# A change to a kernel

A Trainium2 kernel in raw Bass. Each change is traced through the code before it is run; then its result is given, and at the end why.

## The inputs

The reference program's inputs, by name, type and shape:

~~~text
L0_attn_x: float32 [2, 2048, 128]
L0_attn_W_in: float32 [512, 128]
L0_attn_conv_w: float32 [256, 1, 4]
L0_attn_conv_b: float32 [256]
L0_attn_W_x: float32 [96, 256]
L0_attn_W_dt: float32 [256, 64]
L0_attn_b_dt: float32 [256]
L0_attn_A_log: float32 [256, 16]
L0_attn_W_out: float32 [128, 256]
L0_ffn_Wg: float32 [8, 128, 512]
L0_ffn_Wu: float32 [8, 128, 512]
L0_ffn_Wd: float32 [8, 512, 128]
L0_c: float32 [2, 128]
L0_wmod: float32 [128, 768]
~~~

## The kernel

This version passes the check below. Parts that the changes do not touch are left out, as marked.

~~~python
from contextlib import ExitStack
import concourse.bass as bass
from concourse import mybir
F32 = mybir.dt.float32
F32R = mybir.dt.float32r
ALU = mybir.AluOpType
ACT = mybir.ActivationFunctionType
P = 128
B, S, H = 2, 2048, 128
D, N, R, K = 256, 16, 64, 4
NE, F = 8, 512
L = 512
NC = B * S // L
CB = S // L
HALVES = D // P
PAIRS = N // 2
UNITS = PAIRS * HALVES
TB = L // P
FB = F // P
NB = NE * FB
PARTS = 4
BLOCKS = NB // PARTS
SLOTS = 8
EPS = 1e-5
EXP_LN = "natural_log_exp_and_others"
MISC_PRE, MISC_POST = 6, 4
MISC = MISC_PRE + MISC_POST
def is_first(c):
    return isinstance(c, int) and c == 0
def build(nc, x, w_in, cols_in, w_x, w_dt, a_log, w_out, w_gu, w_d, c_t, w_mod, out, bc_dram):
    with ExitStack() as ctx:
        def sb(name, shape, dt=F32):
            return ctx.enter_context(nc.sbuf_tensor(name, shape, dt))
        def bank(name):
            return ctx.enter_context(nc.psum_tensor(name, [P, 512], F32))
        def sem(name):
            return ctx.enter_context(nc.semaphore(name))
        gu_hi = sb("gu_hi", [P, NE, 2, F], F32R)
        gu_lo = sb("gu_lo", [P, NE, 2, F], F32R)
        wd = sb("wd", [P, NB, H])
        w_in_sb = sb("w_in_sb", [P, 2 * D])
        w_x_sb = sb("w_x_sb", [P, HALVES, R + 2 * N])
        w_dt_sb = sb("w_dt_sb", [R, D])
        w_out_sb = sb("w_out_sb", [P, HALVES, H])
        w_out_ga = sb("w_out_ga", [P, B, HALVES, H])
        cols = sb("cols", [P, HALVES, K + 2])
        a_neg = sb("a_neg", [P, HALVES, N])
        ident = sb("ident", [P, P])
        c_sb = sb("c_sb", [P, B])
        sc = sb("sc", [P, B])
        sc_wide = sb("sc_wide", [P, B, P])
        mod_sb = sb("mod_sb", [P, B, 6])
        ga_row = sb("ga_row", [P, B, H])
        ga_sign = sb("ga_sign", [P, B, H])
        gb_sign = sb("gb_sign", [P, B])
        minus_half = sb("minus_half", [P, TB])
        tok_z = sb("tok_z", [P, 2, L])
        tok, tok2 = (tok_z[:, k].rearrange("p (t h) -> p t h", t=TB) for k in range(2))
        ln_in = sb("ln_in", [P, 2, TB, 6])
        ln_mv = sb("ln_mv", [P, 2, TB, 2])
        ln_ve = sb("ln_ve", [P, 2, TB])
        ln_rstd = sb("ln_rstd", [P, 2, TB])
        h1 = sb("h1", [P, L])
        xs_ext = sb("xs_ext", [P, K - 1 + L])
        halo = sb("halo", [P, CB + 1, HALVES, K - 1])
        xc = sb("xc", [P, HALVES, L])
        x_dbl = sb("x_dbl", [P, L])
        log_part = sb("log_part", [P, HALVES, L])
        delta = sb("delta", [P, HALVES, L])
        du = sb("du", [P, HALVES, L])
        ring = sb("ring", [P, SLOTS, 2, L])
# ... lines 72 to 75 left out
        gate = sb("gate", [P, HALVES, L])
        x1 = sb("x1", [P, 2, TB, H])
        h2 = sb("h2", [P, L])
        h2_hi = sb("h2_hi", [P, L], F32R)
        h2_lo = sb("h2_lo", [P, L], F32R)
        p_tile = sb("p_tile", [P, BLOCKS, L])
        f_t = xs_ext[:, 0:L]
        g_bank = [bank("g0"), bank("g1")]
        u_bank = [bank("u0"), bank("u1")]
        acc = bank("acc")
        dbu_bank = [bank("dbu0"), bank("dbu1")]
        misc = bank("misc")
        small_in, gu_in, wd_in = sem("small_in"), sem("gu_in"), sem("wd_in")
        dve_set, act_set, pe_set, pool_set = sem("dve_set"), sem("act_set"), sem("pe_set"), sem("pool_set")
# ... lines 90 to 98 left out
        h1_ready, xs_ready, halo_in, conv_step, conv_done, xc_ready = (
            sem("h1_ready"), sem("xs_ready"), sem("halo_in"), sem("conv_step"), sem("conv_done"), sem("xc_ready"))
        xdbl_ready, z_ready, sp_step, sp_ready, delta_ready, du_ready = (
            sem("xdbl_ready"), sem("z_ready"), sem("sp_step"), sem("sp_ready"), sem("delta_ready"), sem("du_ready"))
        exp_done, dbu_done, scan_step, scan_done, pool_step, unit_reduced = (
            sem("exp_done"), sem("dbu_done"), sem("scan_step"), sem("scan_done"), sem("pool_step"), sem("unit_reduced"))
        gate_ready, r_ready, x1_ready, h2_full, h2_step, h2_ready = (
            sem("gate_ready"), sem("r_ready"), sem("x1_ready"), sem("h2_full"), sem("h2_step"), sem("h2_ready"))
# ... lines 107 to 109 left out
        def chunk_rows(t, c):
            return t[bass.ts(c, P), :]
        def misc_pre(i, k):
            return k if isinstance(i, int) and i < 0 else MISC_PRE + MISC * i + 2 + k
        def misc_post(i, k):
            last = 0 if isinstance(i, int) and i == NC - 1 else MISC_PRE
            return MISC_PRE + MISC * i + k + (last if k >= 2 else 0)
        block = ctx.enter_context(nc.Block())
        @block.sync
        def _(sp):
            def load_x(c):
                if not is_first(c):
                    sp.wait_ge(delta_ready, HALVES * c)
                sp.dma_start(tok_z[:, 0], chunk_rows(x, c)).then_inc(x_loaded, 16)
            def load_residual(c, stored):
                if stored is not None:
                    sp.wait_ge(out_stored, stored)
                sp.dma_start(x1[:, c % 2].rearrange("p t h -> p (t h)"), chunk_rows(x, c)).then_inc(xres_loaded, 16)
            def store_bc(c):
                sp.wait_ge(xdbl_ready, c + 1)
                sp.dma_start(bc_dram[bass.ts(c, 2 * N), :], x_dbl[R:R + 2 * N, :]).then_inc(bc_stored, 16)
            def load_pair(c, j):
                if j == 0:
                    sp.wait_ge(bc_stored, 16 * (c + 1))
                    sp.sem_inc(bc_seen, 1)
                def rows(first):
                    return bc_dram[bass.ds(2 * N * c + first + 2 * j, 2), :].partition_broadcast(P)
                if not (is_first(c) and j < 2):
                    sp.wait_ge(dbu_done, 2 * N * c + 4 * (j - 1))
                sp.dma_start(b_tile[:, j % 2], rows(0)).then_inc(b_loaded[j % 2], 16)
                if not (is_first(c) and j < 4):
                    sp.wait_ge(unit_reduced, UNITS * c + 2 * (j - 3))
                sp.dma_start(c_tile[:, j % 4], rows(N)).then_inc(c_loaded[j % 4], 16)
            def store_out(c):
                sp.wait_ge(out_ready, c + 1)
                sp.dma_start(chunk_rows(out, c), x1[:, c % 2].rearrange("p t h -> p (t h)")).then_inc(out_stored, 16)
            load_x(0)
            for dst, src in ((c_sb, c_t), (w_in_sb, w_in), (cols, cols_in), (w_x_sb, w_x), (w_dt_sb, w_dt),
                             (a_neg, a_log), (w_out_sb, w_out)):
                sp.dma_start(dst[:], src).then_inc(small_in, 16)
            sp.dma_start(b_tile[:].rearrange("p a b l -> p (a b l)")[:, 0:6 * H], w_mod).then_inc(small_in, 16)
            for e in range(NE):
                sp.dma_start(ring[:, e], w_gu[:, e]).then_inc(gu_in, 16)
                sp.wait_ge(gu_in, 16 * (e + 1))
            load_residual(0, None)
            sp.dma_start(wd[:], w_d).then_inc(wd_in, 16)
            store_bc(0)
            sp.wait_ge(pe_set, 2)
            load_pair(0, 0)
            load_pair(0, 1)
            def body(i, pre=True, late=True):
                if pre:
                    load_x(i + 1)
                load_pair(i, 2)
                load_pair(i, 3)
                if late:
                    store_out(i - 2)
                    load_residual(i, 16 * (i - 1))
                load_pair(i, 4)
                load_pair(i, 5)
                if pre:
                    store_bc(i + 1)
                load_pair(i, 6)
                load_pair(i, 7)
                if pre:
                    load_pair(i + 1, 0)
                    load_pair(i + 1, 1)
# ... lines 177 to 183 left out
            store_out(NC - 1)
            sp.wait_ge(out_stored, 16 * NC)
            sp.wait_ge(bc_stored, 16 * NC)
        @block.tensor
        def _(pe):
            def use_misc(k):
                if not is_first(k):
                    pe.wait_ge(misc_drained, k)
            def turn(dst, src, s_done):
                for t in range(TB):
                    last = nc.tensor.transpose(dst(t), src(t), ident[:])
                last.then_inc(s_done, 1)
            def pre_turn(c, k):
                use_misc(k)
                pe.wait_ge(xn_ready[0], c + 1)
                turn(lambda t: misc[:, t * P:(t + 1) * P], lambda t: tok[:, t, :], misc_filled)
            def in_proj(c, k, block_):
                use_misc(k)
                pe.wait_ge(h1_ready, c + 1)
                nc.tensor.matmul(misc[:], w_in_sb[:, block_ * P:(block_ + 1) * P], h1[:], start=True,
                                 stop=True).then_inc(misc_filled, 1)
            def x_proj(c, k):
                use_misc(k)
                pe.wait_ge(xc_ready, 2 * c + 2)
                for hf in range(HALVES):
                    last = nc.tensor.matmul(misc[0:R + 2 * N, :], w_x_sb[:, hf, :], xc[:, hf, :],
                                            start=(hf == 0), stop=(hf == 1))
                last.then_inc(misc_filled, 1)
            def dt_proj(c, k, hf):
                use_misc(k)
                pe.wait_ge(xdbl_ready, c + 1)
                nc.tensor.matmul(misc[:], w_dt_sb[:, hf * P:(hf + 1) * P], x_dbl[0:R, :], start=True,
                                 stop=True).then_inc(misc_filled, 1)
            def out_proj(c, k):
                use_misc(k)
                pe.wait_ge(r_ready, 2 * c + 2)
                for t in range(TB):
                    for hf in range(HALVES):
                        r_t = gate[:, hf, :].rearrange("p (q t) -> p t q", t=TB)[:, t, :]
                        last = nc.tensor.matmul(misc[:, t * P:(t + 1) * P], r_t, w_out_ga[:, c // CB, hf, :],
                                                start=(hf == 0), stop=(hf == 1))
                last.then_inc(misc_filled, 1)
            def post_turn(c, k):
                use_misc(k)
                pe.wait_ge(xn_ready[1], c + 1)
                turn(lambda t: misc[:, t * P:(t + 1) * P], lambda t: tok2[:, t, :], misc_filled)
# ... lines 230 to 240 left out
            def down(c, b):
                pe.wait_ge(p_ready, NB * c + b + 1)
                last = nc.tensor.matmul(acc[:], wd[:, b, :], p_tile[:, b % BLOCKS, :], start=(b == 0),
                                        stop=(b == NB - 1))
                if b == NB - 1:
                    last.then_inc(acc_ready, 1)
            def ffn_tail(c):
                pe.wait_ge(ft_ready, c + 1)
                turn(lambda t: acc[:, t * P:(t + 1) * P],
                     lambda t: f_t.rearrange("p (q t) -> p t q", t=TB)[:, t, :], ft_turned)
            pe.wait_ge(small_in, 16 * 8)
            pe.wait_ge(act_set, 1)
            w_mod_sb = b_tile[:].rearrange("p a b l -> p (a b l)")[:, 0:6 * H]
# ... lines 254 to 256 left out
            last.then_inc(pe_set, 1)
            pe.wait_ge(dve_set, 4)
            for b in range(B):
                last = nc.tensor.matmul(u_bank[0][:, b * H:(b + 1) * H], sc_wide[:, b, :],
# ... lines 261 to 266 left out
            x_proj(0, 3)
            dt_proj(0, 4, 0)
            dt_proj(0, 5, 1)
            def body(i, pre=True, ffn=True):
                tasks = {}
                tasks[0, -1] = lambda: in_proj(i, misc_post(i, 0), 2)
                tasks[0, 1] = lambda: in_proj(i, misc_post(i, 1), 3)
                if pre:
                    tasks[0, 9] = lambda: pre_turn(i + 1, misc_pre(i, 0))
                    tasks[0, 11] = lambda: in_proj(i + 1, misc_pre(i, 1), 0)
                    tasks[0, 14] = lambda: in_proj(i + 1, misc_pre(i, 2), 1)
                    tasks[1, 3] = lambda: x_proj(i + 1, misc_pre(i, 3))
                    tasks[1, 6] = lambda: dt_proj(i + 1, misc_pre(i, 4), 0)
                    tasks[1, 8] = lambda: dt_proj(i + 1, misc_pre(i, 5), 1)
                tasks[3, 5] = lambda: out_proj(i, misc_post(i, 2))
                tasks[3, 15] = lambda: post_turn(i, misc_post(i, 3))
                for part in range(PARTS):
                    for k in range(-1, 2 * BLOCKS):
                        if ffn and k >= 0:
                            (gate_up if k < BLOCKS else down)(i - 1, part * BLOCKS + k % BLOCKS)
                        if (part, k) in tasks:
                            tasks[part, k]()
                if ffn:
                    ffn_tail(i - 1)
# ... lines 291 to 301 left out
        def _(act):
            def turned(c, k, which, dst, s_done):
                act.wait_ge(misc_filled, k + 1)
                b = c // CB
                nc.scalar.activation(dst[:].rearrange("p (q t) -> p t q", t=TB),
                                     misc[:].rearrange("p (t q) -> p t q", t=TB), ACT.Identity,
                                     scale=mod_sb[:, b, which + 1:which + 2],
                                     bias=mod_sb[:, b, which:which + 1]).then_inc(s_done, 1)
                act.wait_ge(s_done, c + 1)
                act.sem_inc(misc_drained, 1)
            def pre_h(c, k):
                turned(c, k, 0, h1, h1_ready)
            def post_h(c, k):
                if not is_first(c):
                    act.wait_ge(h2_ready, c)
                turned(c, k, 3, h2, h2_full)
            def take_xs(c, k, hf):
                act.wait_ge(misc_filled, k + 1)
                if not (is_first(c) and hf == 0):
                    act.wait_ge(conv_done, HALVES * c + hf)
                nc.scalar.activation(xs_ext[:, K - 1:], misc[:], ACT.Copy).then_inc(xs_ready, 1)
                act.wait_ge(xs_ready, HALVES * c + hf + 1)
                act.sem_inc(misc_drained, 1)
            def silu_xc(c, hf):
                act.wait_ge(conv_done, HALVES * c + hf + 1)
                nc.scalar.activation(xc[:, hf, :], xc[:, hf, :], ACT.Silu).then_inc(xc_ready, 1)
            def take_xdbl(c, k):
                act.wait_ge(misc_filled, k + 1)
                if not is_first(c):
                    act.wait_ge(bc_stored, 16 * c)
                nc.scalar.activation(x_dbl[0:R + 2 * N, :], misc[0:R + 2 * N, :], ACT.Copy).then_inc(xdbl_ready, 1)
                act.wait_ge(xdbl_ready, c + 1)
                act.sem_inc(misc_drained, 1)
            def take_z(c, k, hf):
                act.wait_ge(misc_filled, k + 1)
                bias = cols[:, hf, K + 1:K + 2]
                nc.scalar.activation(tok_z[:, hf, :], misc[:], ACT.Identity, bias=bias)
                if not is_first(c):
                    act.wait_ge(delta_ready, HALVES * c)
                nc.scalar.activation(log_part[:, hf, :], misc[:], ACT.Abs, bias=bias).then_inc(z_ready, 1)
                act.wait_ge(z_ready, HALVES * c + hf + 1)
                act.sem_inc(misc_drained, 1)
            def softplus(c):
                act.wait_ge(z_ready, HALVES * (c + 1))
                for hf in range(HALVES):
                    nc.scalar.activation(log_part[:, hf, :], log_part[:, hf, :], ACT.Exp, scale=-1.0).then_inc(sp_step, 1)
                for hf in range(HALVES):
                    act.wait_ge(sp_step, HALVES * c + hf + 1)
                    nc.scalar.activation(log_part[:, hf, :], log_part[:, hf, :], ACT.Ln, bias=1.0).then_inc(sp_ready, 1)
            def exps(c, j):
                for hf in range(HALVES):
                    u = HALVES * j + hf
                    act.wait_ge(delta_ready, HALVES * c + HALVES)
                    if is_first(c) and u < SLOTS:
                        act.wait_ge(lo_done, u + 1)
                    else:
                        act.wait_ge(unit_reduced, UNITS * c + u - SLOTS + 1)
                    for m in range(2):
                        n = 2 * j + m
                        last = nc.scalar.activation(ring[:, u % SLOTS, m, :], delta[:, hf, :], ACT.Exp,
                                                    scale=a_neg[:, hf, n:n + 1])
                    last.then_inc(exp_done, 1)
            def silu_gate(c, k, hf):
                act.wait_ge(misc_filled, k + 1)
                nc.scalar.activation(gate[:, hf, :], misc[:], ACT.Silu).then_inc(gate_ready, 1)
                act.wait_ge(gate_ready, HALVES * c + hf + 1)
                act.sem_inc(misc_drained, 1)
            def silu_g(c, b):
                act.wait_ge(g_ready, NB * c + b + 1)
                nc.scalar.activation(p_tile[:, b % BLOCKS, :], g_bank[b % 2][:], ACT.Silu).then_inc(silu_done, 1)
            def ffn_out(c):
                act.wait_ge(acc_ready, c + 1)
                nc.scalar.activation(f_t, acc[:], ACT.Identity, scale=mod_sb[:, c // CB, 5:6]).then_inc(ft_ready, 1)
            act.wait_ge(small_in, 16 * 8)
            nc.scalar.activation(sc[:], c_sb[:], ACT.Silu).then_inc(act_set, 1)
            nc.scalar.activation(a_neg[:], a_neg[:], ACT.Exp).then_inc(act_set, 1)
            act.wait_ge(act_set, 2)
            nc.scalar.activation(a_neg[:], a_neg[:], ACT.Copy, scale=-1.0).then_inc(act_set, 1)
            for e in range(NE):
                act.wait_ge(gu_in, 16 * (e + 1))
                nc.scalar.activation(gu_hi[:, e], ring[:, e], ACT.Copy).then_inc(hi_done, 1)
            act.wait_ge(dve_set, 10)
            act.wait_ge(act_set, 3)
            pre_h(0, 0)
# ... lines 386 to 396 left out
            def body(i, pre=True, ffn=True):
                for part in range(PARTS):
                    if part < 3 or pre:
                        nc.scalar.preload_act_table_set(EXP_LN)
                    if part < 3:
                        exps(i, 2 * part + 2)
                        exps(i, 2 * part + 3)
                        if part == 2 and pre:
                            softplus(i + 1)
                    elif pre:
                        exps(i + 1, 0)
                        exps(i + 1, 1)
                    nc.scalar.preload_act_table(ACT.Silu)
                    if part == 0:
                        silu_gate(i, misc_post(i, 0), 0)
                    if part == 1 and pre:
                        silu_xc(i + 1, 0)
                        silu_xc(i + 1, 1)
                    for k in range(BLOCKS):
                        if ffn:
                            silu_g(i - 1, part * BLOCKS + k)
                        if part == 0 and k == 1:
                            silu_gate(i, misc_post(i, 1), 1)
                        if part == 1 and pre and k in (3, 6):
                            if k == 3:
                                take_xdbl(i + 1, misc_pre(i, 3))
                            else:
                                take_z(i + 1, misc_pre(i, 4), 0)
                    if part == 0 and pre:
                        pre_h(i + 1, misc_pre(i, 0))
                        take_xs(i + 1, misc_pre(i, 1), 0)
                        take_xs(i + 1, misc_pre(i, 2), 1)
                    if part == 1 and pre:
                        take_z(i + 1, misc_pre(i, 5), 1)
                    if part == 3:
                        if ffn:
                            ffn_out(i - 1)
                        post_h(i, misc_post(i, 3))
            body(0, ffn=False)
            with act.Fori(1, NC - 1) as i:
                body(i)
            body(NC - 1, pre=False)
            for b in range(NB):
                silu_g(NC - 1, b)
            ffn_out(NC - 1)
        @block.vector
        def _(dve):
            def norm_stats(which, c, src):
                step, base = ln_step[which], 4 * c
                stats, mv = ln_in[:, which], ln_mv[:, which]
                for t in range(TB):
                    last = nc.vector.bn_stats(stats[:, t, :], src(t))
                last.then_inc(step, 1)
                dve.wait_ge(step, base + 1)
                dve.sem_inc(step, 1)
                for t in range(TB):
                    last = nc.vector.bn_aggr(mv[:, t, :], stats[:, t, :])
                last.then_inc(step, 1)
                dve.wait_ge(step, base + 3)
                nc.vector.tensor_scalar(ln_ve[:, which, :], mv[:, :, 1], EPS, None, ALU.add).then_inc(step, 1)
            def norm_apply(which, c, src, dst):
                dve.wait_ge(ln_ready[which], c + 1)
                for t in range(TB):
                    last = nc.vector.tensor_scalar(dst(t), src(t), ln_mv[:, which, t, 0:1],
                                                   ln_rstd[:, which, t:t + 1], ALU.subtract, ALU.mult)
                last.then_inc(xn_ready[which], 1)
            def pre_stats(c):
                dve.wait_ge(x_loaded, 16 * (c + 1))
                norm_stats(0, c, lambda t: tok[:, t, :])
            def pre_apply(c):
                norm_apply(0, c, lambda t: tok[:, t, :], lambda t: tok[:, t, :])
            def conv(c, hf):
                n_step, n_halo = (K - 1) * (HALVES * c + hf), 2 * (HALVES * c + hf)
                nc.vector.tensor_copy(xs_ext[:, 0:K - 1], halo[:, c % CB, hf, :]).then_inc(halo_in, 1)
                dve.wait_ge(halo_in, n_halo + 1)
                dve.wait_ge(xs_ready, HALVES * c + hf + 1)
                nc.vector.tensor_copy(halo[:, c % CB + 1, hf, :], xs_ext[:, L:]).then_inc(halo_in, 1)
                nc.vector.tensor_scalar(xc[:, hf, :], xs_ext[:, K - 1:], cols[:, hf, K - 1:K], cols[:, hf, K:K + 1],
                                        ALU.mult, ALU.add).then_inc(conv_step, 1)
                for k in range(K - 1):
                    dve.wait_ge(conv_step, n_step + k + 1)
                    nc.vector.scalar_tensor_tensor(out=xc[:, hf, :], in0=xs_ext[:, k:k + L],
                                                   scalar=cols[:, hf, k:k + 1], in1=xc[:, hf, :], op0=ALU.mult,
                                                   op1=ALU.add).then_inc(conv_step if k < K - 2 else conv_done, 1)
                dve.wait_ge(halo_in, n_halo + 2)
                dve.wait_ge(conv_done, HALVES * c + hf + 1)
            def finish_delta(c, hf):
                if hf == 0 and not is_first(c):
                    dve.wait_ge(exp_done, UNITS * c)
                dve.wait_ge(sp_ready, HALVES * c + hf + 1)
                nc.vector.scalar_tensor_tensor(out=delta[:, hf, :], in0=tok_z[:, hf, :], scalar=0.0,
                                               in1=log_part[:, hf, :], op0=ALU.max,
                                               op1=ALU.add).then_inc(delta_ready, 1)
            def take_du(c, hf):
                dve.wait_ge(delta_ready, HALVES * c + hf + 1)
                nc.vector.tensor_tensor(du[:, hf, :], delta[:, hf, :], xc[:, hf, :], ALU.mult).then_inc(du_ready, 1)
            def dbu(c, j, hf, m):
                if m == 0:
                    dve.wait_ge(b_loaded[j % 2], 16 * (PAIRS // 2 * c + j // 2 + 1))
                    dve.wait_ge(du_ready, HALVES * c + HALVES)
                if not (is_first(c) and j == 0 and hf == 0):
                    dve.wait_ge(scan_step, 2 * N * c + 2 * (HALVES * j + hf) + m - 1)
                nc.vector.tensor_tensor(dbu_bank[m][:], du[:, hf, :], b_tile[:, j % 2, m, :],
                                        ALU.mult).then_inc(dbu_done, 1)
            def scan(c, j, hf, m):
                u = HALVES * j + hf
                if m == 0:
                    dve.wait_ge(exp_done, UNITS * c + u + 1)
                dve.wait_ge(dbu_done, 2 * N * c + 2 * u + m + 1)
                n = 2 * j + m
                h = ring[:, u % SLOTS, m, :]
                nc.vector.tensor_tensor_scan(h, h, dbu_bank[m][:], carry[:, c % CB, hf, n:n + 1], ALU.mult,
                                             ALU.add).then_inc(scan_step, 1)
            def keep_carry(c, j, hf):
                u = HALVES * j + hf
                dve.wait_ge(scan_step, 2 * N * c + 2 * u + 2)
                nc.vector.tensor_copy(carry[:, c % CB + 1, hf, 2 * j:2 * j + 2],
                                      ring[:, u % SLOTS, :, L - 1]).then_inc(scan_done, 1)
            def times_u(c, b):
                dve.wait_ge(silu_done, NB * c + b + 1)
                dve.wait_ge(u_ready, NB * c + b + 1)
                p = p_tile[:, b % BLOCKS, :]
                nc.vector.tensor_tensor(p, u_bank[b % 2][:], p, ALU.mult).then_inc(p_ready, 1)
            def residual(c, k):
                dve.wait_ge(misc_filled, k + 1)
                dve.wait_ge(xres_loaded, 16 * (c + 1))
                t = x1[:, c % 2].rearrange("p t h -> p (t h)")
                nc.vector.tensor_tensor(t, misc[:], t, ALU.add).then_inc(x1_ready, 1)
                dve.wait_ge(x1_ready, c + 1)
                dve.sem_inc(misc_drained, 1)
            def post_stats(c):
                norm_stats(1, c, lambda t: x1[:, c % 2, t, :])
            def post_apply(c):
                norm_apply(1, c, lambda t: x1[:, c % 2, t, :], lambda t: tok2[:, t, :])
            def split_h2(c):
                dve.wait_ge(h2_full, c + 1)
                nc.vector.tensor_copy(h2_hi[:], h2[:]).then_inc(h2_step, 1)
                dve.wait_ge(h2_step, c + 1)
                nc.vector.tensor_tensor(h2_lo[:], h2[:], h2_hi[:].bitcast(F32), ALU.subtract).then_inc(h2_ready, 1)
            def add_ffn(c):
                dve.wait_ge(ft_turned, c + 1)
                t = x1[:, c % 2].rearrange("p t h -> p (t h)")
                nc.vector.tensor_tensor(t, acc[:], t, ALU.add).then_inc(out_ready, 1)
            nc.vector.memset(halo[:], 0.0).then_inc(dve_set, 1)
            nc.vector.memset(carry[:], 0.0).then_inc(dve_set, 1)
            nc.vector.memset(sc_wide[:], 1.0).then_inc(dve_set, 1)
            dve.wait_ge(act_set, 1)
            dve.wait_ge(dve_set, 3)
            for b in range(B):
                last = nc.vector.tensor_scalar(sc_wide[:, b, :], sc_wide[:, b, :], sc[:, b:b + 1], None, ALU.mult)
            last.then_inc(dve_set, 1)
            pre_stats(0)
            pre_apply(0)
            dve.wait_ge(pe_set, 1)
            nc.vector.tensor_copy(mod_sb[:], acc[:, 0:6 * B].rearrange("p (k b) -> p b k", b=B)).then_inc(dve_set, 1)
            dve.wait_ge(dve_set, 5)
            for k in (1, 4):
                last = nc.vector.tensor_scalar(mod_sb[:, :, k], mod_sb[:, :, k], 1.0, None, ALU.add)
            last.then_inc(dve_set, 1)
            def clamp(v, sign, count):
                nc.vector.tensor_scalar(sign, v, 0.0, 2.0, ALU.is_ge, ALU.mult).then_inc(dve_set, 1)
                dve.wait_ge(dve_set, count + 1)
                nc.vector.tensor_scalar(sign, sign, -1.0, None, ALU.add).then_inc(dve_set, 1)
                dve.wait_ge(dve_set, count + 2)
                nc.vector.tensor_tensor(v, v, sign, ALU.mult).then_inc(dve_set, 1)
                dve.wait_ge(dve_set, count + 3)
                nc.vector.scalar_tensor_tensor(out=v, in0=v, scalar=0.25, in1=sign, op0=ALU.max,
                                               op1=ALU.mult).then_inc(dve_set, 1)
                dve.wait_ge(dve_set, count + 4)
            clamp(mod_sb[:, :, 5], gb_sign[:], 6)
            dve.wait_ge(pe_set, 2)
            nc.vector.tensor_copy(ga_row[:], u_bank[0][:, 0:B * H].rearrange("p (b h) -> p b h", b=B)).then_inc(dve_set, 1)
            dve.wait_ge(dve_set, 11)
            clamp(ga_row[:], ga_sign[:], 11)
            for b in range(B):
                for hf in range(HALVES):
                    last = nc.vector.tensor_tensor(w_out_ga[:, b, hf, :], w_out_sb[:, hf, :], ga_row[:, b, :], ALU.mult)
            last.then_inc(dve_set, 1)
            dve.wait_ge(dve_set, 16)
            conv(0, 0)
            conv(0, 1)
# ... lines 578 to 580 left out
            late = []
            def unit(c, j, hf, mults):
                def mult():
                    if mults:
                        mults.pop(0)()
                dbu(c, j, hf, 0)
                keep_late()
                mult()
                dbu(c, j, hf, 1)
                mult()
                scan(c, j, hf, 0)
                mult()
                scan(c, j, hf, 1)
                mult()
                late.append((c, j, hf))
            def keep_late():
                if late:
                    keep_carry(*late.pop())
            for j in range(2):
                for hf in range(HALVES):
                    unit(0, j, hf, [])
            keep_late()
            def body(i, pre=True, ffn=True):
                for part in range(PARTS):
                    mults = [lambda b=b: times_u(i - 1, b)
                             for b in range(part * BLOCKS, (part + 1) * BLOCKS)] if ffn else []
                    c, j = (i, 2 * part + 2) if part < 3 else (i + 1, 0)
                    scans = part < 3 or pre
                    if part == 3 and pre:
                        take_du(i + 1, 0)
                        take_du(i + 1, 1)
                        dve.wait_ge(scan_done, UNITS * (i + 1))
                    if scans:
                        unit(c, j, 0, [])
                    if part == 0 and pre:
                        keep_late()
                        pre_stats(i + 1)
                    if scans:
                        unit(c, j, 1, [])
                        keep_late()
                    if part == 0 and pre:
                        pre_apply(i + 1)
                    if part == 1 and pre:
                        conv(i + 1, 1)
                    if part == 2 and pre:
                        finish_delta(i + 1, 0)
                        finish_delta(i + 1, 1)
                    if scans:
                        unit(c, j + 1, 0, mults)
                        keep_late()
                    else:
                        for _ in range(BLOCKS // 2):
                            mults.pop(0)()
                    if part == 3:
                        residual(i, misc_post(i, 2))
                        post_stats(i)
                    if scans:
                        unit(c, j + 1, 1, mults)
                        keep_late()
                    while mults:
                        mults.pop(0)()
                    if part == 0 and pre:
                        conv(i + 1, 0)
                    if part == 3:
                        post_apply(i)
                        split_h2(i)
                if ffn:
                    add_ffn(i - 1)
            body(0, ffn=False)
            with dve.Fori(1, NC - 1) as i:
                body(i)
            body(NC - 1, pre=False)
# ... lines 653 to 656 left out
        def _(pool):
            def rstd(which, c):
                pool.wait_ge(ln_step[which], 4 * (c + 1))
                nc.gpsimd.tensor_tensor(ln_rstd[:, which, :], ln_ve[:, which, :], minus_half[:],
                                        ALU.pow).then_inc(ln_ready[which], 1)
            def reduce_unit(c, j, hf):
                u = HALVES * j + hf
                step = 2 * (UNITS * c + u)
                pool.wait_ge(scan_done, UNITS * c + u + 1)
                if hf == 0:
                    pool.wait_ge(c_loaded[j % 4], 16 * (PAIRS // 4 * c + j // 4 + 1))
                hc = ring[:, u % SLOTS]
                nc.gpsimd.tensor_tensor(hc, hc, c_tile[:, j % 4], ALU.mult).then_inc(pool_step, 1)
                pool.wait_ge(pool_step, step + 1)
                if j == 0:
                    nc.gpsimd.tensor_tensor(y[:, hf, :], hc[:, 0, :], hc[:, 1, :], ALU.add).then_inc(unit_reduced, 1)
                    pool.sem_inc(pool_step, 1)
                else:
                    nc.gpsimd.tensor_tensor(hc[:, 0, :], hc[:, 0, :], hc[:, 1, :], ALU.add).then_inc(pool_step, 1)
                    pool.wait_ge(pool_step, step + 2)
                    pool.wait_ge(unit_reduced, UNITS * c + u - 1)
                    nc.gpsimd.tensor_tensor(y[:, hf, :], y[:, hf, :], hc[:, 0, :], ALU.add).then_inc(unit_reduced, 1)
            def gated(c):
                pool.wait_ge(unit_reduced, UNITS * (c + 1))
                pool.wait_ge(gate_ready, HALVES * (c + 1))
                for hf in range(HALVES):
                    nc.gpsimd.tensor_tensor(gate[:, hf, :], gate[:, hf, :], y[:, hf, :], ALU.mult).then_inc(r_ready, 1)
            nc.gpsimd.memset(minus_half[:], -0.5).then_inc(pool_set, 1)
            nc.gpsimd.memset(ident[:], 0.0).then_inc(pool_set, 1)
            pool.wait_ge(pool_set, 2)
            nc.gpsimd.affine_select(out=ident[:], in_=ident[:], compare_op=ALU.not_equal, fill=1.0, base=0,
                                    pattern=[[-1, P]], channel_multiplier=1).then_inc(pool_set, 1)
            rstd(0, 0)
            for e in range(NE):
                pool.wait_ge(hi_done, e + 1)
                nc.gpsimd.tensor_tensor(gu_lo[:, e], ring[:, e], gu_hi[:, e].bitcast(F32),
                                        ALU.subtract).then_inc(lo_done, 1)
            for j in range(2):
                for hf in range(HALVES):
                    reduce_unit(0, j, hf)
            def body(i, pre=True):
                for part in range(PARTS):
                    c, j = (i, 2 * part + 2) if part < 3 else (i + 1, 0)
                    if part == 3:
                        gated(i)
                    for k in range(2 * HALVES):
                        if part < 3 or pre:
                            reduce_unit(c, j + k // HALVES, k % HALVES)
                        if part == 0 and k == 0 and pre:
                            rstd(0, i + 1)
                        if part == 3 and k == 1:
                            rstd(1, i)
            with pool.Fori(0, NC - 1) as i:
                body(i)
            body(NC - 1, pre=False)
def kernel(**inputs):
    import numpy as np
    import concourse.bacc as bacc
    from concourse.bass_utils import run_bass_kernel_spmd
    a = {k: np.asarray(v) for k, v in inputs.items()}
    def halves(t):
        return t.reshape(HALVES, P, -1).transpose(1, 0, 2)
    cols = np.concatenate([halves(a["L0_attn_conv_w"].reshape(D, K)), halves(a["L0_attn_conv_b"].reshape(D, 1)),
                           halves(a["L0_attn_b_dt"].reshape(D, 1))], axis=2)
# ... lines 721 to 736 left out
    t = {k: nc.dram_tensor("in_" + k, v.shape, F32, kind="ExternalInput").ap() for k, v in arrays.items()}
    out = nc.dram_tensor("out_tokens", (NC * P, TB * H), F32, kind="ExternalOutput").ap()
    bc_dram = nc.dram_tensor("bc_rows", (NC * 2 * N, L), F32, kind="Internal").ap()
# ... lines 740 to 744 left out
~~~

## The check

Each version is built for the chip and then run in the instruction-level simulator with its race detector on. The run must end, and the outputs must be finite and agree with the reference within bounds. A version can fail by a data race, a semaphore race, a deadlock, NaN or inf, wrong values, a read of memory that it has not written, or a refusal by the build. The simulator fills memory that was never written with NaN and refuses most reads of bytes that still belong to an earlier tile.

## Change 1, to the kernel above

~~~diff
--- before.py
+++ after.py
@@ -41,17 +41,13 @@
         w_in_sb = sb("w_in_sb", [P, 2 * D])
         w_x_sb = sb("w_x_sb", [P, HALVES, R + 2 * N])
         w_dt_sb = sb("w_dt_sb", [R, D])
-        w_out_sb = sb("w_out_sb", [P, HALVES, H])
         w_out_ga = sb("w_out_ga", [P, B, HALVES, H])
         cols = sb("cols", [P, HALVES, K + 2])
         a_neg = sb("a_neg", [P, HALVES, N])
         ident = sb("ident", [P, P])
         c_sb = sb("c_sb", [P, B])
         sc = sb("sc", [P, B])
-        sc_wide = sb("sc_wide", [P, B, P])
         mod_sb = sb("mod_sb", [P, B, 6])
-        ga_row = sb("ga_row", [P, B, H])
-        ga_sign = sb("ga_sign", [P, B, H])
         gb_sign = sb("gb_sign", [P, B])
         minus_half = sb("minus_half", [P, TB])
         tok_z = sb("tok_z", [P, 2, L])
@@ -61,7 +57,7 @@
         ln_ve = sb("ln_ve", [P, 2, TB])
         ln_rstd = sb("ln_rstd", [P, 2, TB])
         h1 = sb("h1", [P, L])
-        xs_ext = sb("xs_ext", [P, K - 1 + L])
+        xs_ext = sb("xs_ext", [P, HALVES, K - 1 + L])
         halo = sb("halo", [P, CB + 1, HALVES, K - 1])
         xc = sb("xc", [P, HALVES, L])
         x_dbl = sb("x_dbl", [P, L])
@@ -79,7 +75,8 @@
         h2_hi = sb("h2_hi", [P, L], F32R)
         h2_lo = sb("h2_lo", [P, L], F32R)
         p_tile = sb("p_tile", [P, BLOCKS, L])
-        f_t = xs_ext[:, 0:L]
+        sc_wide, ga_row, ga_sign, w_out_sb = (p_tile[:, k, 0:2 * P].rearrange("p (b h) -> p b h", b=2) for k in range(4))
+        f_t = xs_ext[:, 0, 0:L]
         g_bank = [bank("g0"), bank("g1")]
         u_bank = [bank("u0"), bank("u1")]
         acc = bank("acc")
@@ -145,8 +142,9 @@
                 sp.dma_start(chunk_rows(out, c), x1[:, c % 2].rearrange("p t h -> p (t h)")).then_inc(out_stored, 16)
             load_x(0)
             for dst, src in ((c_sb, c_t), (w_in_sb, w_in), (cols, cols_in), (w_x_sb, w_x), (w_dt_sb, w_dt),
-                             (a_neg, a_log), (w_out_sb, w_out)):
+                             (a_neg, a_log)):
                 sp.dma_start(dst[:], src).then_inc(small_in, 16)
+            sp.dma_start(w_out_sb, w_out).then_inc(small_in, 16)
             sp.dma_start(b_tile[:].rearrange("p a b l -> p (a b l)")[:, 0:6 * H], w_mod).then_inc(small_in, 16)
             for e in range(NE):
                 sp.dma_start(ring[:, e], w_gu[:, e]).then_inc(gu_in, 16)
@@ -270,16 +268,16 @@
             def body(i, pre=True, ffn=True):
                 tasks = {}
                 tasks[0, -1] = lambda: in_proj(i, misc_post(i, 0), 2)
-                tasks[0, 1] = lambda: in_proj(i, misc_post(i, 1), 3)
+                tasks[0, 0] = lambda: in_proj(i, misc_post(i, 1), 3)
                 if pre:
-                    tasks[0, 9] = lambda: pre_turn(i + 1, misc_pre(i, 0))
-                    tasks[0, 11] = lambda: in_proj(i + 1, misc_pre(i, 1), 0)
-                    tasks[0, 14] = lambda: in_proj(i + 1, misc_pre(i, 2), 1)
+                    tasks[0, 2] = lambda: pre_turn(i + 1, misc_pre(i, 0))
+                    tasks[0, 4] = lambda: in_proj(i + 1, misc_pre(i, 1), 0)
+                    tasks[0, 6] = lambda: in_proj(i + 1, misc_pre(i, 2), 1)
                     tasks[1, 3] = lambda: x_proj(i + 1, misc_pre(i, 3))
                     tasks[1, 6] = lambda: dt_proj(i + 1, misc_pre(i, 4), 0)
                     tasks[1, 8] = lambda: dt_proj(i + 1, misc_pre(i, 5), 1)
                 tasks[3, 5] = lambda: out_proj(i, misc_post(i, 2))
-                tasks[3, 15] = lambda: post_turn(i, misc_post(i, 3))
+                tasks[3, 13] = lambda: post_turn(i, misc_post(i, 3))
                 for part in range(PARTS):
                     for k in range(-1, 2 * BLOCKS):
                         if ffn and k >= 0:
@@ -317,9 +315,9 @@
                 turned(c, k, 3, h2, h2_full)
             def take_xs(c, k, hf):
                 act.wait_ge(misc_filled, k + 1)
-                if not (is_first(c) and hf == 0):
-                    act.wait_ge(conv_done, HALVES * c + hf)
-                nc.scalar.activation(xs_ext[:, K - 1:], misc[:], ACT.Copy).then_inc(xs_ready, 1)
+                if not is_first(c):
+                    act.wait_ge(conv_done, HALVES * c)
+                nc.scalar.activation(xs_ext[:, hf, K - 1:], misc[:], ACT.Copy).then_inc(xs_ready, 1)
                 act.wait_ge(xs_ready, HALVES * c + hf + 1)
                 act.sem_inc(misc_drained, 1)
             def silu_xc(c, hf):
@@ -407,31 +405,29 @@
                         exps(i + 1, 0)
                         exps(i + 1, 1)
                     nc.scalar.preload_act_table(ACT.Silu)
+                    behind = {}
                     if part == 0:
-                        silu_gate(i, misc_post(i, 0), 0)
+                        behind[-1] = lambda: silu_gate(i, misc_post(i, 0), 0)
+                        behind[0] = lambda: silu_gate(i, misc_post(i, 1), 1)
+                        if pre:
+                            behind[2] = lambda: pre_h(i + 1, misc_pre(i, 0))
+                            behind[4] = lambda: take_xs(i + 1, misc_pre(i, 1), 0)
+                            behind[6] = lambda: take_xs(i + 1, misc_pre(i, 2), 1)
                     if part == 1 and pre:
                         silu_xc(i + 1, 0)
                         silu_xc(i + 1, 1)
-                    for k in range(BLOCKS):
-                        if ffn:
+                        behind[3] = lambda: take_xdbl(i + 1, misc_pre(i, 3))
+                        behind[6] = lambda: take_z(i + 1, misc_pre(i, 4), 0)
+                        behind[7] = lambda: take_z(i + 1, misc_pre(i, 5), 1)
+                    for k in range(-1, BLOCKS):
+                        if ffn and k >= 0:
                             silu_g(i - 1, part * BLOCKS + k)
-                        if part == 0 and k == 1:
-                            silu_gate(i, misc_post(i, 1), 1)
-                        if part == 1 and pre and k in (3, 6):
-                            if k == 3:
-                                take_xdbl(i + 1, misc_pre(i, 3))
-                            else:
-                                take_z(i + 1, misc_pre(i, 4), 0)
-                    if part == 0 and pre:
-                        pre_h(i + 1, misc_pre(i, 0))
-                        take_xs(i + 1, misc_pre(i, 1), 0)
-                        take_xs(i + 1, misc_pre(i, 2), 1)
-                    if part == 1 and pre:
-                        take_z(i + 1, misc_pre(i, 5), 1)
+                        if k in behind:
+                            behind[k]()
                     if part == 3:
+                        post_h(i, misc_post(i, 3))
                         if ffn:
                             ffn_out(i - 1)
-                        post_h(i, misc_post(i, 3))
             body(0, ffn=False)
             with act.Fori(1, NC - 1) as i:
                 body(i)
@@ -467,15 +463,15 @@
                 norm_apply(0, c, lambda t: tok[:, t, :], lambda t: tok[:, t, :])
             def conv(c, hf):
                 n_step, n_halo = (K - 1) * (HALVES * c + hf), 2 * (HALVES * c + hf)
-                nc.vector.tensor_copy(xs_ext[:, 0:K - 1], halo[:, c % CB, hf, :]).then_inc(halo_in, 1)
+                nc.vector.tensor_copy(xs_ext[:, hf, 0:K - 1], halo[:, c % CB, hf, :]).then_inc(halo_in, 1)
                 dve.wait_ge(halo_in, n_halo + 1)
                 dve.wait_ge(xs_ready, HALVES * c + hf + 1)
-                nc.vector.tensor_copy(halo[:, c % CB + 1, hf, :], xs_ext[:, L:]).then_inc(halo_in, 1)
-                nc.vector.tensor_scalar(xc[:, hf, :], xs_ext[:, K - 1:], cols[:, hf, K - 1:K], cols[:, hf, K:K + 1],
+                nc.vector.tensor_copy(halo[:, c % CB + 1, hf, :], xs_ext[:, hf, L:]).then_inc(halo_in, 1)
+                nc.vector.tensor_scalar(xc[:, hf, :], xs_ext[:, hf, K - 1:], cols[:, hf, K - 1:K], cols[:, hf, K:K + 1],
                                         ALU.mult, ALU.add).then_inc(conv_step, 1)
                 for k in range(K - 1):
                     dve.wait_ge(conv_step, n_step + k + 1)
-                    nc.vector.scalar_tensor_tensor(out=xc[:, hf, :], in0=xs_ext[:, k:k + L],
+                    nc.vector.scalar_tensor_tensor(out=xc[:, hf, :], in0=xs_ext[:, hf, k:k + L],
                                                    scalar=cols[:, hf, k:k + 1], in1=xc[:, hf, :], op0=ALU.mult,
                                                    op1=ALU.add).then_inc(conv_step if k < K - 2 else conv_done, 1)
                 dve.wait_ge(halo_in, n_halo + 2)
@@ -517,6 +513,11 @@
                 dve.wait_ge(u_ready, NB * c + b + 1)
                 p = p_tile[:, b % BLOCKS, :]
                 nc.vector.tensor_tensor(p, u_bank[b % 2][:], p, ALU.mult).then_inc(p_ready, 1)
+            def gated(c):
+                dve.wait_ge(gate_ready, HALVES * (c + 1))
+                dve.wait_ge(unit_reduced, UNITS * (c + 1))
+                for hf in range(HALVES):
+                    nc.vector.tensor_tensor(gate[:, hf, :], gate[:, hf, :], y[:, hf, :], ALU.mult).then_inc(r_ready, 1)
             def residual(c, k):
                 dve.wait_ge(misc_filled, k + 1)
                 dve.wait_ge(xres_loaded, 16 * (c + 1))
@@ -539,7 +540,7 @@
                 nc.vector.tensor_tensor(t, acc[:], t, ALU.add).then_inc(out_ready, 1)
             nc.vector.memset(halo[:], 0.0).then_inc(dve_set, 1)
             nc.vector.memset(carry[:], 0.0).then_inc(dve_set, 1)
-            nc.vector.memset(sc_wide[:], 1.0).then_inc(dve_set, 1)
+            nc.vector.memset(sc_wide, 1.0).then_inc(dve_set, 1)
             dve.wait_ge(act_set, 1)
             dve.wait_ge(dve_set, 3)
             for b in range(B):
@@ -565,9 +566,9 @@
                 dve.wait_ge(dve_set, count + 4)
             clamp(mod_sb[:, :, 5], gb_sign[:], 6)
             dve.wait_ge(pe_set, 2)
-            nc.vector.tensor_copy(ga_row[:], u_bank[0][:, 0:B * H].rearrange("p (b h) -> p b h", b=B)).then_inc(dve_set, 1)
+            nc.vector.tensor_copy(ga_row, u_bank[0][:, 0:B * H].rearrange("p (b h) -> p b h", b=B)).then_inc(dve_set, 1)
             dve.wait_ge(dve_set, 11)
-            clamp(ga_row[:], ga_sign[:], 11)
+            clamp(ga_row, ga_sign, 11)
             for b in range(B):
                 for hf in range(HALVES):
                     last = nc.vector.tensor_tensor(w_out_ga[:, b, hf, :], w_out_sb[:, hf, :], ga_row[:, b, :], ALU.mult)
@@ -601,49 +602,53 @@
                     unit(0, j, hf, [])
             keep_late()
             def body(i, pre=True, ffn=True):
-                for part in range(PARTS):
-                    mults = [lambda b=b: times_u(i - 1, b)
-                             for b in range(part * BLOCKS, (part + 1) * BLOCKS)] if ffn else []
-                    c, j = (i, 2 * part + 2) if part < 3 else (i + 1, 0)
-                    scans = part < 3 or pre
-                    if part == 3 and pre:
-                        take_du(i + 1, 0)
-                        take_du(i + 1, 1)
-                        dve.wait_ge(scan_done, UNITS * (i + 1))
-                    if scans:
-                        unit(c, j, 0, [])
+                def mults(part, first, n):
+                    return [lambda b=b: times_u(i - 1, b)
+                            for b in range(part * BLOCKS + first, part * BLOCKS + first + n)] if ffn else []
+                for part in range(PARTS - 1):
+                    j = 2 * part + 2
+                    if part == 0 and pre:
+                        pre_stats(i + 1)
+                    if part == 1 and pre:
+                        conv(i + 1, 1)
+                    unit(i, j, 0, [])
                     if part == 0 and pre:
                         keep_late()
-                        pre_stats(i + 1)
-                    if scans:
-                        unit(c, j, 1, [])
-                        keep_late()
-                    if part == 0 and pre:
                         pre_apply(i + 1)
-                    if part == 1 and pre:
-                        conv(i + 1, 1)
+                    unit(i, j, 1, [])
+                    keep_late()
                     if part == 2 and pre:
                         finish_delta(i + 1, 0)
                         finish_delta(i + 1, 1)
-                    if scans:
-                        unit(c, j + 1, 0, mults)
-                        keep_late()
-                    else:
-                        for _ in range(BLOCKS // 2):
-                            mults.pop(0)()
-                    if part == 3:
-                        residual(i, misc_post(i, 2))
-                        post_stats(i)
-                    if scans:
-                        unit(c, j + 1, 1, mults)
-                        keep_late()
-                    while mults:
-                        mults.pop(0)()
+                    unit(i, j + 1, 0, mults(part, 0, 4))
+                    unit(i, j + 1, 1, mults(part, 4, 4))
+                    keep_late()
                     if part == 0 and pre:
                         conv(i + 1, 0)
-                    if part == 3:
-                        post_apply(i)
-                        split_h2(i)
+                if pre:
+                    take_du(i + 1, 0)
+                    take_du(i + 1, 1)
+                    dve.wait_ge(scan_done, UNITS * (i + 1))
+                    unit(i + 1, 0, 0, [])
+                    unit(i + 1, 0, 1, [])
+                    unit(i + 1, 1, 0, mults(3, 0, 4))
+                    keep_late()
+                else:
+                    for mult in mults(3, 0, 4):
+                        mult()
+                gated(i)
+                for mult in mults(3, 4, 2):
+                    mult()
+                residual(i, misc_post(i, 2))
+                post_stats(i)
+                for mult in mults(3, 6, 2):
+                    mult()
+                if pre:
+                    unit(i + 1, 1, 1, [lambda: post_apply(i)])
+                    keep_late()
+                else:
+                    post_apply(i)
+                split_h2(i)
                 if ffn:
                     add_ffn(i - 1)
             body(0, ffn=False)
@@ -668,19 +673,21 @@
                 hc = ring[:, u % SLOTS]
                 nc.gpsimd.tensor_tensor(hc, hc, c_tile[:, j % 4], ALU.mult).then_inc(pool_step, 1)
                 pool.wait_ge(pool_step, step + 1)
+                nc.gpsimd.tensor_tensor(hc[:, 0, :], hc[:, 0, :], hc[:, 1, :], ALU.add).then_inc(pool_step, 1)
                 if j == 0:
-                    nc.gpsimd.tensor_tensor(y[:, hf, :], hc[:, 0, :], hc[:, 1, :], ALU.add).then_inc(unit_reduced, 1)
-                    pool.sem_inc(pool_step, 1)
+                    return
+                pool.wait_ge(pool_step, step + 2)
+                if j == 1:
+                    if hf == 0 and not is_first(c):
+                        pool.wait_ge(r_ready, HALVES * c)
+                    so_far = ring[:, (u - HALVES) % SLOTS, 0, :]
                 else:
-                    nc.gpsimd.tensor_tensor(hc[:, 0, :], hc[:, 0, :], hc[:, 1, :], ALU.add).then_inc(pool_step, 1)
-                    pool.wait_ge(pool_step, step + 2)
                     pool.wait_ge(unit_reduced, UNITS * c + u - 1)
-                    nc.gpsimd.tensor_tensor(y[:, hf, :], y[:, hf, :], hc[:, 0, :], ALU.add).then_inc(unit_reduced, 1)
-            def gated(c):
-                pool.wait_ge(unit_reduced, UNITS * (c + 1))
-                pool.wait_ge(gate_ready, HALVES * (c + 1))
-                for hf in range(HALVES):
-                    nc.gpsimd.tensor_tensor(gate[:, hf, :], gate[:, hf, :], y[:, hf, :], ALU.mult).then_inc(r_ready, 1)
+                    so_far = y[:, hf, :]
+                nc.gpsimd.tensor_tensor(y[:, hf, :], so_far, hc[:, 0, :], ALU.add).then_inc(unit_reduced, 1)
+                if (j, hf) == (1, 1):
+                    pool.wait_ge(unit_reduced, UNITS * c + 2)
+                    pool.sem_inc(unit_reduced, 2)
             nc.gpsimd.memset(minus_half[:], -0.5).then_inc(pool_set, 1)
             nc.gpsimd.memset(ident[:], 0.0).then_inc(pool_set, 1)
             pool.wait_ge(pool_set, 2)
@@ -695,17 +702,18 @@
                 for hf in range(HALVES):
                     reduce_unit(0, j, hf)
             def body(i, pre=True):
+                if pre:
+                    rstd(0, i + 1)
                 for part in range(PARTS):
                     c, j = (i, 2 * part + 2) if part < 3 else (i + 1, 0)
+                    if part < 3 or pre:
+                        reduce_unit(c, j, 0)
+                        reduce_unit(c, j, 1)
+                        reduce_unit(c, j + 1, 0)
                     if part == 3:
-                        gated(i)
-                    for k in range(2 * HALVES):
-                        if part < 3 or pre:
-                            reduce_unit(c, j + k // HALVES, k % HALVES)
-                        if part == 0 and k == 0 and pre:
-                            rstd(0, i + 1)
-                        if part == 3 and k == 1:
-                            rstd(1, i)
+                        rstd(1, i)
+                    if part < 3 or pre:
+                        reduce_unit(c, j + 1, 1)
             with pool.Fori(0, NC - 1) as i:
                 body(i)
             body(NC - 1, pre=False)
~~~

### Trace

1. Diff, in order.
 - `w_out_sb`, `sc_wide`, `ga_row`, `ga_sign` become views of `p_tile[:, k, 0:2 * P]`, k = 0..3. The w_out DMA moves out of its loop.
 - `xs_ext` gains a HALVES axis; `f_t` becomes its half 0.
 - PE: tasks move to (0,0), (0,2), (0,4), (0,6) and (3,13).
 - ACT: `take_xs` gets a new wait. `behind` runs drains after the matching `silu_g`. `post_h` goes before `ffn_out`.
 - DVE: `conv` takes the half index, `gated` arrives from Pool, and `body` is reordered.
 - Pool: j = 0 sums stay in `ring`, `y` starts at j = 1, `unit_reduced` gets `sem_inc(..., 2)`, and both `rstd` calls move.

2. Views in `p_tile`. Names 0..3 are `sc_wide`, `ga_row`, `ga_sign`, `w_out_sb`, so w_out lands in slot 3, 256 floats. `small_in` receives 6 + 1 + 1 = 8 DMAs, which matches `16 * 8`. DVE reads `w_out_sb` after `pe_set`, and PE had waited for `small_in` before it. `sc_wide` is memset before its multiply. Legality: all are plain fp32 SBUF operands starting at partition 0. Space: four 1 KiB tiles go and `xs_ext` grows by 2060 B, so SBUF shrinks.

3. Could `silu_g(0, 1)` overwrite `ga_row` while DVE forms `w_out_ga`? ACT itself waits only for `dve_set` 10. However, the first `silu_g` is in body(1) and waits for `g_ready`. PE reaches gate_up(0, ·) after `out_proj(0)`, which waits for `r_ready` 2. DVE `gated(0)` gives that, after `dve.wait_ge(dve_set, 16)`. PE's reads of `sc_wide` are also earlier in its stream, and the Trainium skill states that matmuls complete in program order.

4. `xs_ext`. `take_xs(c, ·, hf)` waits `conv_done` 2c, so both convolutions of c-1 have read it; for c = 0 nothing earlier reads either half. `f_t` fills half 0, columns 0..511, in part 3. ACT had passed `silu_xc(i + 1, 0)`, which waits for conv(i+1, 0). The next writer of columns 0..2 is DVE's conv(i+2, 0), after `add_ffn(i - 1)` waited `ft_turned`. The next writer of columns 3.. is ACT, after a `misc_filled` that PE gives later than `ffn_tail`. The last `ffn_out(NC - 1)` follows `acc_ready`, again after the earlier tail on PE.

5. Misc numbering. PE fills post 0, post 1, pre 0..5, post 2, post 3; for i = 1 these are 16, 17, 18..23, 24, 25. ACT drains 16 and 17 at k = -1 and 0, 18..20 at 2, 4, 6, then 21..23 in part 1 at 3, 6, 7; DVE drains 24 and ACT 25. Each ACT drain follows the `silu_g` of a block that PE issues before the fill. Fill 23 stands at PE k = 8, behind `down(i - 1, 8)`. That waits for times_u of block 8, and all eight `silu_g` of the part precede the take.

6. Does part 0 deadlock? `pre_turn(i + 1)` at k = 2 waits `xn_ready[0]`. DVE gives it in `pre_apply`, after unit(i, 2, 0), which needs no FFN block. `pre_apply` needs Pool's `rstd(0, i + 1)`, first in Pool's body; that waits for `pre_stats(i + 1)`, first in DVE's. `x_loaded` comes from `load_x(i + 1)`, which waits `delta_ready` 2(i+1), from body(i-1) part 2. SP's preceding load_pair(i, 1) waits for `dbu_done` 32i and `unit_reduced` 16i-4, both from chunk i-1. `conv(i + 1, 1)` at the start of part 1 needs fill 20's take, done at k = 6 of part 0. No cycle.

7. Part 3 with FFN. The order in DVE is: units, mults 0..3, `gated`, mults 4 and 5, `residual`, `post_stats`, mults 6 and 7, then `post_apply` inside unit(i+1, 1, 1). PE issues gate_up 0..5, `out_proj`, gate_up 6, 7, down. gate_up's waits are left out; with two banks, block 5 can need at most block 3's multiply, which precedes `gated`. Mults 4, 5 need blocks 4, 5, issued before `out_proj`. Mults 6, 7 come after `residual`, hence after `out_proj`. post_turn at k = 13 follows down block 5. Its `xn_ready[1]` needs `rstd(1, i)`, which Pool runs after unit (i+1, 1, 0), whose carry DVE kept before `gated`.

8. Could ACT's swap hang the tail? `post_h` waits for post_turn; PE then runs downs 6, 7 and gives `acc_ready` for `ffn_out`. DVE waits `h2_full`, splits, then waits `ft_turned`. `split_h2` cannot overwrite weights' input early, because post_turn follows all eight gate_ups of part 3.

9. Pool accounting, chunk c. Units 0 and 1 give no `unit_reduced`. Unit 2 adds 1, giving 16c+1; unit 3 gives 16c+2; after waiting for that, `sem_inc` gives 16c+4. ACT's u = 8 waits 16c+1: slot 0 has then been read as `so_far`. u = 9 waits 16c+2: slot 1 likewise. u = 10, 11 wait 16c+3, 16c+4, after units 2 and 3. Unit 4 waits 16c+3, unit 15 waits 16c+14. Next chunk's u = 0 waits 16c+9, which is unit 8. SP's `c_tile` waits of 16c+2 and 16c+4 for j = 4, 5 likewise imply the old pairs' products are done.

10. `pool_step` rises by two per unit as the base `2 * (UNITS * c + u)` expects. The j = 0 sum is not waited at once. Can unit 1's wait for 3 pass early? Increments come from one engine queue, described in the Trainium skill as strict FIFO per Q7 core. The sum is read at unit 2 after a wait for `step + 2` = 6, which counts unit 0's two.

11. `y`. Is it overwritten before `gated` reads it? Pool waits `r_ready` 2c before writing at j = 1, hf = 0; `gated(c - 1)` brings it to 2c. DVE issues `gated(i)` after unit(i+1, 1, 0), while its `unit_reduced` 16(i+1) needs only chunk i, so neither waits on the other in a ring. The first chunk skips the wait, and nothing reads `y` before. `gate` is rewritten by ACT only after an `in_proj` that PE issues after `out_proj`.

12. DVE bookkeeping. Each `mults(part, first, 4)` is exhausted by the four `mult()` calls in its unit. `late` is empty at each body end, so every unit's `scan_done` is given, and chunk i+1 waits for 16(i+1). The last body runs mults 0..3 directly, with no units. Body(0) has empty lists, and its `post_apply` still runs in the unit.

13. `tok_z`. `post_apply(i)` writes half 1 after `finish_delta(i + 1, 1)` on the same engine, which `take_du` had waited for. `take_z(i + 1, ·, 1)` overwrites it after post_turn(i-1) on PE.

14. Weighing. No fault is found. The riskiest access is Pool reading unit 0's sum from `ring` at j = 1 after the slot could be thought free; `unit_reduced` staying at 16c until that read completes closes it. What remains open are gate_up's unseen waits. The forecast is a pass.

Verdict before the run: it passes the check (chance of passing: 86 in 100).

### Result

The version passed the check.

## Why change 1 passed

A near version failed with a data race:

~~~text
RaceCondition: Single-core race (core 0)
WRITE(y) without proper synchronization with prior op READ(y) which is DVE instruction #175, but this WRITE is only synchronized with DVE instructions through #165.
Prior Instruction I-2790 : DVE TensorTensor wait:S[unit_reduced]>=16 out=[dt.float32@gate_set:[[1024, 128], [1, 512]]] in=[dt.float32@gate_set:[[1024, 128], [1, 512]], dt.float32@y_set:[[1024, 128], [1, 512]]] op=AluOpType.mult  update:S[r_ready]++1
[cut]
~~~

From that version to this one:

~~~diff
--- before.py
+++ after.py
@@ -674,12 +674,19 @@
                 nc.gpsimd.tensor_tensor(hc, hc, c_tile[:, j % 4], ALU.mult).then_inc(pool_step, 1)
                 pool.wait_ge(pool_step, step + 1)
+                nc.gpsimd.tensor_tensor(hc[:, 0, :], hc[:, 0, :], hc[:, 1, :], ALU.add).then_inc(pool_step, 1)
                 if j == 0:
-                    nc.gpsimd.tensor_tensor(y[:, hf, :], hc[:, 0, :], hc[:, 1, :], ALU.add).then_inc(unit_reduced, 1)
-                    pool.sem_inc(pool_step, 1)
+                    return
+                pool.wait_ge(pool_step, step + 2)
+                if j == 1:
+                    if hf == 0 and not is_first(c):
+                        pool.wait_ge(r_ready, HALVES * c)
+                    so_far = ring[:, (u - HALVES) % SLOTS, 0, :]
                 else:
-                    nc.gpsimd.tensor_tensor(hc[:, 0, :], hc[:, 0, :], hc[:, 1, :], ALU.add).then_inc(pool_step, 1)
-                    pool.wait_ge(pool_step, step + 2)
                     pool.wait_ge(unit_reduced, UNITS * c + u - 1)
-                    nc.gpsimd.tensor_tensor(y[:, hf, :], y[:, hf, :], hc[:, 0, :], ALU.add).then_inc(unit_reduced, 1)
+                    so_far = y[:, hf, :]
+                nc.gpsimd.tensor_tensor(y[:, hf, :], so_far, hc[:, 0, :], ALU.add).then_inc(unit_reduced, 1)
+                if (j, hf) == (1, 1):
+                    pool.wait_ge(unit_reduced, UNITS * c + 2)
+                    pool.sem_inc(unit_reduced, 2)
             nc.gpsimd.memset(minus_half[:], -0.5).then_inc(pool_set, 1)
             nc.gpsimd.memset(ident[:], 0.0).then_inc(pool_set, 1)
~~~

The weak place is `y`. Change 1 moves `gated` from Pool to DVE, so DVE now reads `y` for chunk i while Pool may already be reducing chunk i + 1. DVE issues `gated(i)` only after `unit(i + 1, 1, 0, mults(3, 0, 4))`, and by then the scans of pair 0 have released Pool.

The near version still wrote `y[:, hf, :]` at `j == 0`, with no wait on `r_ready`. Its message names a `WRITE(y)` against a DVE read, I-2790, which waits `S[unit_reduced]>=16` and increments `r_ready`. That is `gated(0)`. The writer is cut from the message; it is likely Pool's `j == 0` add of chunk 1. The write was ordered with DVE through #165, while the read is #175.

In this version the pair 0 sum stays in `ring`, and `y` is first written at `j == 1`, after `pool.wait_ge(r_ready, HALVES * c)`. For c = 1 that is 2, which both multiplies of `gated(0)` supply. The rule comes from the message: a write must be ordered after the earlier read on another engine.

In the kernel before the change, `gated(i)` stood on Pool itself, ahead of that `reduce_unit` in one queue. The simulator's pass shows nothing about the chip, which was not run.

The trace in hindsight. The forecast was right. Step 11 decided it: Pool waits for `r_ready` 2c before writing `y` at j = 1, and `gated(c - 1)` brings the count to 2c. Step 9 closes the cost of that move, since `unit_reduced` stays at 16c until unit 2 has read slot 0. Step 14 ranked the `ring` read as riskiest, whereas the near run failed at `y`, which step 11 had closed. Step 7 rested partly on the waits of `gate_up`, which are left out; the pass settles that doubt for the simulator only.

To carry over. When a reader of a shared buffer moves to another engine, check that the buffer's next writer waits for the moved reader's completion.
